# A change to a kernel

A Trainium2 kernel in raw Bass. Each change is traced through the code before it is run; then its result is given, and at the end why.

## The inputs

From the reference program:

~~~python
kernel_name = 'mk_gnn_preln_d2_gnn_r64_73597c'
_drawn_inputs = setup_inputs
def setup_inputs(seed: int=0):
    np.random.seed(seed)
    _w = jnp.asarray
    def _rec_inputs():
        import jax
        import jax.numpy as jnp
        _gk = jax.random.key(seed)
        x = -0.000202 + 1 * jax.random.normal(jax.random.fold_in(_gk, 1), (100000, 128), jnp.float32)
        src = jax.random.randint(jax.random.fold_in(_gk, 2), (50000,), 0, 100000, jnp.int32)
        dst = jax.random.randint(jax.random.fold_in(_gk, 3), (50000,), 0, 100000, jnp.int32)
        _o = jnp.argsort(dst, stable=True)
        src = src[_o]
        dst = dst[_o]
        edge_type_200 = jax.random.randint(jax.random.fold_in(_gk, 13), (50000,), 0, 200, jnp.int32)
        return (x, src, dst, edge_type_200)
    x, src, dst, edge_type_200 = _rec_inputs()
    def _L0_gnn_setup():
        import jax, jax.numpy as jnp
        import numpy as np
        N = 50000
        E = 500000
        R = 200
        DIN = 128
        DREL = 128
        DOUT = 128
        SLOPE = 0.01
        key = jax.random.key(seed)
        ks = jax.random.split(key, 6)
        x = jax.random.normal(ks[0], (N, DIN), dtype=jnp.float32)
        relation_embedding = jax.random.normal(ks[1], (R, DREL), dtype=jnp.float32)
        edge_index = jax.random.randint(ks[2], (2, E), 0, N, dtype=jnp.int32)
        edge_type = jax.random.randint(ks[3], (E,), 0, R, dtype=jnp.int32)
        W1 = jax.random.normal(ks[4], (2 * DIN + DREL, DOUT), dtype=jnp.float32) * 0.05
        b1 = jnp.zeros((DOUT,), dtype=jnp.float32)
        w2 = jax.random.normal(ks[5], (DOUT,), dtype=jnp.float32) * 0.05
        return {'x': x, 'relation_embedding': relation_embedding, 'W1': W1, 'b1': b1, 'w2': w2, 'edge_index': edge_index, 'edge_type': edge_type}
    _L0_gnn_all = _L0_gnn_setup()
    _L0_gnn_in = {k: v for k, v in _L0_gnn_all.items() if k in ('relation_embedding', 'W1', 'b1', 'w2')}
    del _L0_gnn_all
    def _L1_gnn_setup():
        import jax, jax.numpy as jnp
        import numpy as np
        N_NODES = 100000
        N_EDGES = 25000
        D_FEAT = 128
        key = jax.random.key(seed)
        k1, k2, k3 = jax.random.split(key, 3)
        feats = jax.random.normal(k1, (N_NODES, D_FEAT), dtype=jnp.float32)
        src = jax.random.randint(k2, (N_EDGES,), 0, N_NODES, dtype=jnp.int64)
        dst = jax.random.randint(k3, (N_EDGES,), 0, N_NODES, dtype=jnp.int64)
        return {'feats': feats, 'src': src, 'dst': dst}
    _L1_gnn_all = _L1_gnn_setup()
    _L1_gnn_in = {k: v for k, v in _L1_gnn_all.items() if k in ()}
    del _L1_gnn_all
    return {'x': x, 'src': src, 'dst': dst, 'edge_type_200': edge_type_200, 'L0_gnn_relation_embedding': _L0_gnn_in['relation_embedding'], 'L0_gnn_W1': _L0_gnn_in['W1'], 'L0_gnn_b1': _L0_gnn_in['b1'], 'L0_gnn_w2': _L0_gnn_in['w2']}
def setup_inputs(seed=0):
    import zlib
    import numpy as np
    out = dict(_drawn_inputs(seed))
    spreads = {'L0_gnn_b1': (0.0, 0.1)}
    factors = {'L0_gnn_w2': 6.054}
    for name, (base, spread) in spreads.items():
        noise = np.random.default_rng([zlib.crc32(name.encode()), seed]).standard_normal(out[name].shape)
        drawn = base * np.exp(spread * noise) if base else spread * noise
        out[name] = jnp.asarray(drawn.astype(out[name].dtype))
    for name, factor in factors.items():
        out[name] = (out[name] * factor).astype(out[name].dtype)
    return out
~~~

## The kernel

This version passes the check below. Parts that the changes do not touch are left out, as marked.

~~~python
import concourse.bass as bass
from concourse import mybir
from contextlib import ExitStack
P = 128
D = 128
GS = 16
BG = 4
NBLK = GS // BG
EPS = 1e-5
SLOPE = 0.01
FAR = float(2.0 ** 100)
SKIP = float(2 ** 20)
# ... lines 13 to 19 left out
        self.engine, self.semaphore, self.done = engine, semaphore, done
# ... lines 21 to 29 left out
def general_path(nc, ctx, sem, buffers, x, src_e, dst_e, typ_e, out):
# ... lines 31 to 33 left out
    N, T = x.shape[0], dst_e.shape[1] // P
    NP = -(-N // (GS * P)) * GS * P
    C = D + 1
# ... lines 37 to 44 left out
    cb, gathered, joined, ha = (flat(xe[:, 0, 2 * k:2 * k + 2, :], C) for k in (1, 2, 3, 4))
# ... lines 46 to 102 left out
    with nc.Block() as block:
        ready = sem("g_ready")
        @block.vector
        def _(dve):
# ... lines 107 to 109 left out
            v.memset(gathered, 0.0)
# ... lines 111 to 128 left out
    with nc.Block() as block:
# ... lines 130 to 143 left out
        def _(pool):
            last_row, last_rel = nc.gpsimd.to_reg(N - 1), nc.gpsimd.to_reg(R - 1)
            with nc.gpsimd.Fori(0, T) as t:
# ... lines 147 to 150 left out
                gather(gathered, relw_d, typ_i, last_rel, moved)
# ... lines 152 to 160 left out
        def _(dve):
            with nc.vector.Fori(0, T) as t:
# ... lines 163 to 173 left out
                chain.then(v.tensor_tensor(cb, y_p[:, 0, 0:C], gathered, ALU.add))
# ... lines 175 to 199 left out
    with nc.Block() as block:
# ... lines 201 to 211 left out
        def _(pool):
            last_row = nc.gpsimd.to_reg(N - 1)
            with nc.gpsimd.Fori(0, T) as t:
# ... lines 215 to 217 left out
                gather(gathered, sum_d, dst_i, last_row, moved)
# ... lines 219 to 226 left out
        def _(dve):
            with nc.vector.Fori(0, T) as t:
# ... lines 229 to 238 left out
                chain.then(v.tensor_tensor(joined, y_p[:, 0, 0:C], gathered, ALU.add))
# ... lines 240 to 254 left out
    def dense(name, a, sums, to, per, roots, arithmetic):
        walk, inner = sem(name), sem(name + "_dve")
        with nc.Block() as block:
            @block.sync
            def _(sp):
                def tile(t, n):
                    sp.wait_ge(walk, 49 * t + 1)
                    sp.dma_start(x_src[0:n, :], rows_of(a, t, n)).then_inc(walk, 16)
                    sp.dma_start(gathered[0:n, :], rows_of(sums, t, n)).then_inc(walk, 16)
# ... lines 264 to 292 left out
    def first_layer(chain, roots, t):
        chain.then(v.tensor_scalar(other, gathered[:, D:C], 0.5, None, ALU.max))
        chain.then(v.reciprocal(inverse, other))
        chain.then(v.tensor_scalar(h_src, gathered[:, 0:D], inverse, None, ALU.mult))
        chain.then(v.scalar_tensor_tensor(h_dst, h_src, SLOPE, h_src, ALU.mult, ALU.max))
        chain.then(v.tensor_tensor(x_dst, x_src, h_dst, ALU.add))
    dense("g_first", x, sum_d, mid_d, 5, None, first_layer)
    with nc.Block() as block:
# ... lines 301 to 312 left out
        def _(pool):
            last_row = nc.gpsimd.to_reg(N - 1)
            with nc.gpsimd.Fori(0, T) as t:
# ... lines 316 to 318 left out
                gather(gathered, agg_d, dst_i, last_row, moved)
# ... lines 320 to 327 left out
        def _(dve):
            with nc.vector.Fori(0, T) as t:
                chain = Chain(dve, inner, t, KGD)
                dve.wait_ge(walk, KG * t + 65)
                chain.then(v.tensor_copy(dst_f, dst_i))
                norm_relu(chain, ha[:, 0:D], x_src, roots, t, 0)
                v.memset(shift, 0.0).then_inc(walk, 1)
                dve.wait_ge(walk, KG * t + 67)
                chain.then(v.tensor_scalar(same, c_p[:, 0, 0:P], dst_f, None, ALU.is_equal))
                v.memset(shift, 0.0).then_inc(walk, 1)
                dve.wait_ge(walk, KG * t + 69)
                chain.then(v.tensor_tensor(joined, y_p[:, 0, 0:C], gathered, ALU.add))
                assert chain.n == KGD, chain.n
                v.memset(shift, 0.0).then_inc(walk, 1)
        @block.tensor
        def _(pe):
            with nc.tensor.Fori(0, T) as t:
                pe.wait_ge(walk, KG * t + 66)
                nc.tensor.transpose(c_p[:, 0, 0:P], dst_f.to_broadcast([P, P]), ident[:, :]).then_inc(walk, 1)
                pe.wait_ge(walk, KG * t + 68)
                nc.tensor.matmul(y_p[:, 0, 0:C], same, ha, start=True, stop=True).then_inc(walk, 1)
        @block.scalar
        def _(act):
            nc.scalar.preload_act_table_set("natural_log_exp_and_others")
            with nc.scalar.Fori(0, T) as t:
                roots.scalar_turn(act, t)
    def second_layer(chain, roots, t):
        norm_relu(chain, h_src, x_src, roots, t, 0)
        chain.then(v.tensor_scalar(other, gathered[:, D:C], 0.5, None, ALU.is_lt))
        chain.then(v.scalar_tensor_tensor(h_dst, h_src, other, gathered[:, 0:D], ALU.mult, ALU.add))
        chain.then(v.tensor_tensor(x_dst, x_src, h_dst, ALU.add))
    dense("g_second", mid_d, agg_d, out, NORM + 3, Roots("g_second", 1), second_layer)
UN = 3
UE = 2
NODES = UN * P
SLOTS = UE * P
QU = 4
XS = 13
XPRE = 5
HALF = 196
NIN = 6
XE = 16
CR = 32
TB = 2
LB = 8
SB_ = 8
LAG = 15
FOREIGN = 400.0
UG = 8
SPANS = ((0, 2), (1, 3), (3, 2), (4, 3), (6, 2))
UT = len(SPANS)
LB2 = 3
XE2 = 8
XS2 = 14
FIRST = (4, 2)
T_COUNT, T_CHAIN, T_WINDOW, T_APART = 60, 120, 150, 22
class Ring:
    def __init__(self, sem, name, slots, quantum):
        self.sems = [sem(f"{name}{s}") for s in range(slots)]
        self.slots, self.quantum = slots, quantum
    def of(self, n):
        return self.sems[n % self.slots]
    def count(self, n):
        return self.quantum * (n // self.slots + 1)
def gnn_two_layers(nc, x, src_e, dst_e, typ_e, rel, w1, b1, w2, out):
    f32, bf16, i32, u32 = mybir.dt.float32, mybir.dt.bfloat16, mybir.dt.int32, mybir.dt.uint32
    ALU, ACT, AX = mybir.AluOpType, mybir.ActivationFunctionType, mybir.AxisListType.X
    N = x.shape[0]
    W = dst_e.shape[1]
    EC = W // P
    R = rel.shape[0]
    RB = R - P
    RA = P - RB
    RC = 3 * RB - P
    C = D + 1
    NU = -(-N // NODES)
    NQ = -(-NU // QU)
    TC = 3
    TU = -(-NU // TC)
    assert TU * TC == NU and TU <= P and EC == 2 * HALF
    REST = N - (NU - 1) * NODES
    GROUPS = -(-N // P)
    NU2 = -(-GROUPS // UG)
    NG2 = NU2 * UG
    assert NU2 <= P and NG2 - 2 == GROUPS and NG2 - 2 == UN * NU - 1
    assert NU - (NQ - 1) * QU == 1 and P < REST < 2 * P
    tab_d = nc.dram_tensor("tab_d", (W, 3), f32, kind="Internal").ap()
    borders_d = nc.dram_tensor("borders_d", (NG2 + 8, 1), f32, kind="Internal").ap()
    scan_d = nc.dram_tensor("scan_d", (NU * UE, 4 * P), f32, kind="Internal").ap()
    place_d = nc.dram_tensor("place_d", (NU, SLOTS), bf16, kind="Internal").ap()
    types_d = nc.dram_tensor("types_d", (NU, SLOTS), bf16, kind="Internal").ap()
    x1_d = nc.dram_tensor("x1_d", (N, D), f32, kind="Internal").ap()
    ctx = ExitStack()
    with ctx:
        def sb(name, shape, dt):
            return ctx.enter_context(nc.sbuf_tensor(name, shape, dt))
        def pb(name, shape, dt):
            return ctx.enter_context(nc.psum_tensor(name, shape, dt))
        def sem(name):
            return ctx.enter_context(nc.semaphore(name))
        ident = sb("ident", [P, P], f32)
        row = sb("row", [P, SLOTS], bf16)
        col = sb("col", [P, 2], f32)
        gbase = sb("gbase", [P, TC, UE], f32)
        ones = sb("ones", [P, 1], f32)
        w1s = sb("w1s", [P, 3, D], f32)
        w1a = sb("w1a", [P, C], f32)
        w1b = sb("w1b", [P, C], f32)
        ub = sb("ub", [P, 1], f32)
# ... lines 437 to 441 left out
        idx2 = sb("idx2", [P, UT * NU2], u32)
        plc2 = sb("plc2", [P, UT * NU2], f32)
# ... lines 444 to 446 left out
        ends2, from2, wrong2 = small2[0:NU2, 15:24], small2[0:NU2, 24:30], small2[0:NU2, 30:36]
        minus2, at2 = small2[0:NU2, 36:41], small2[0:NU2, 41:46].bitcast(i32)
# ... lines 449 to 452 left out
        win2 = spare1[0:NU2, :].rearrange("p (c t) -> p c t", t=3)
        pl2, skip2, idf2 = (spare2[0:NU2, k * P:(k + 1) * P] for k in range(3))
        idx_t = sb("idx_t", [P, UE * NU], u32)
        plc_t = sb("plc_t", [P, UE * NU], f32)
        none_t = sb("none_t", [P, UN * NU], f32)
        xn = sb("xn", [P, XS, QU * UN, D], f32)
        xe = sb("xe", [P, XE, UE, D], f32)
# ... lines 460 to 475 left out
        LC = max(LB * (UN + UE), LB2 * (UG + UT + 1))
# ... lines 477 to 505 left out
        gathered = Ring(sem, "gathered", XE, 16 * UE)
# ... lines 507 to 523 left out
        def parts2_of(a, q):
            at = q * UG * P
            if q < NU2 - 1:
# ... lines 527 to 561 left out
        with ExitStack() as ctx1:
            block = ctx1.enter_context(nc.Block())
            @block.sync
            def _(sp):
                def first_x(q):
                    for rows_, g0, g1, np_ in parts_of(x, q):
                        sp.dma_start(xn[0:np_, q, g0:g1, :], rows_).then_inc(x_in.of(q), 16)
# ... lines 569 to 589 left out
            def _(pool):
# ... lines 591 to 618 left out
                for e in range(UE):
                    pool.wait_ge(k_idxc, e + 1)
                    for u in range(FIRST[e]):
                        j = e * TU + u
                        g.indirect_dma_start(out=xe[:, u, e, :], out_offset=None, in_=x,
                                             in_offset=bass.IndirectOffsetOnAxis(ap=idx_t[:, j:j + 1], axis=0),
                                             bounds_check=last_row, oob_is_err=False).then_inc(gathered.of(u), 16)
# ... lines 626 to 696 left out
                    steps.then(v.tensor_tensor(pl[:, k, 0, :], gwin[:, k, 0, :, 0], base[:, k, 0:1].to_broadcast([TU, P + 1]), ALU.subtract))
                    steps.then(v.tensor_scalar(limit[:, k:k + 1], pl[:, k, 0, P:P + 1], float(SLOTS), None, ALU.min))
                    steps.then(v.tensor_scalar(fo[:, k, 0, 0:P], pl[:, k, 0, 0:P], limit[:, k:k + 1], None, ALU.is_ge))
                    steps.then(v.tensor_reduce(nfo[:, k:k + 1], fo[:, k, 0, 0:P], AX, ALU.add))
                    steps.then(v.scalar_tensor_tensor(a1[:, k:k + 1], s0c[:, k:k + 1], float(P), nfo[:, k:k + 1], ALU.add, ALU.subtract))
                    steps.then(v.tensor_scalar(a1c[:, k:k + 1], a1[:, k:k + 1], float(W - P - 1), None, ALU.min))
                    v.tensor_copy(win_at[1][:, k:k + 1], a1c[:, k:k + 1]).then_inc(k_win[1], 1)
                def rows_of(e):
                    p, f = pl[:, :, e, 0:P], fo[:, :, e, 0:P]
                    v.scalar_tensor_tensor(half(idf, e), f, SKIP, gwin[:, :, e, 0:P, 1], ALU.mult, ALU.add).then_inc(k_idx, 1)
                    steps.then(v.scalar_tensor_tensor(half(far, e), f, SKIP, p, ALU.mult, ALU.add))
                    v.tensor_scalar(half(pq, e), half(far, e), FOREIGN, None, ALU.min).then_inc(k_plc, 1)
                def tables_of(e):
                    dve.wait_ge(k_plc, e + 1)
                    v.tensor_copy(half(plb, e), half(pq, e)).then_inc(k_places, 1)
                    v.tensor_copy(half(tyb, e), gwin[:, :, e, 0:P, 2]).then_inc(k_types, 1)
                rows_of(0)
                dve.wait_ge(k_idxT, 1)
                v.tensor_copy(idx_t[:, 0:TU], c_p[:, 0, 0:TU]).then_inc(k_idxc, 1)
                tables_of(0)
                for c, n in ((0, P), (1, RB)):
                    if c == 0:
                        dve.wait_ge(k_relw, 1)
                    steps.then(v.tensor_tensor(relw[0:n, c, 0:D], t_p[0:n, 1, c * P:c * P + D], b1b[0:n, :], ALU.add))
                    dot_w2(relw[0:n, c, D:C], relw[0:n, c, 0:D], n)
                for k in range(TC):
                    dve.wait_ge(k_winl[1][k], 16)
                steps.then(v.tensor_tensor(pl[:, :, 1, :], gwin[:, :, 1, :, 0], base[:, :, 1:2].to_broadcast([TU, TC, P + 1]), ALU.subtract))
                steps.then(v.tensor_scalar(fo[:, :, 1, :], pl[:, :, 1, :], float(SLOTS), None, ALU.is_ge))
                rows_of(1)
                v.tensor_scalar(over[:, 0, :], pl[:, :, 1, 0], 0.0, None, ALU.is_lt)
                steps.then(v.tensor_scalar(over[:, 1, :], pl[:, :, 1, P], float(SLOTS), None, ALU.is_lt))
                v.tensor_reduce(bad[0:TU, 1:2], over.rearrange("p j k -> p (j k)"), AX, ALU.add).then_inc(k_bad, 1)
                dve.wait_ge(k_idxT, UE)
                v.tensor_copy(idx_t[:, TU:2 * TU], c_p[:, 0, TU:2 * TU]).then_inc(k_idxc, 1)
                tables_of(1)
                v.tensor_copy(idx_t[:, 2 * TU:TC * TU], c_p[:, 0, 2 * TU:TC * TU])
                v.tensor_copy(idx_t[:, TC * TU:2 * TC * TU], c_p[:, 1, 0:TC * TU])
                dve.wait_ge(k_flag, 1)
                steps.then(v.tensor_scalar(badf, flag_p, 0.5, None, ALU.is_gt))
                v.tensor_copy(general2[0:1, 0:1], badf)
                v.tensor_copy(general[0:1, 0:1], badf).then_inc(k_ready, 1)
                dve.wait_ge(k_ready, 2)
        xe_g = part(4 * GS * D, start=0).rearrange("p (a b c) -> p a b c", a=4, c=D)
        ae_g, sel_g = (part(8 * D).rearrange("p (a b c) -> p a b c", a=2, c=D) for _ in range(2))
        rows_g = part(8 * P).rearrange("p (a b) -> p a b", b=P)
        tiny_g = part(12 * 2 * GS).rearrange("p (a b) -> p a b", b=2 * GS)
        general_buffers = (ident, w1a, w1s, ub, relw, R, t_p, c_p, y_p, xe_g, ae_g, sel_g, rows_g, tiny_g)
        flag = nc.values_load(general[0:1, 0:1], min_val=0, max_val=1, skip_runtime_bounds_check_because="the chip makes it 0 or 1")
        with nc.If(flag == 0), ExitStack() as ctx2:
# ... lines 747 to 753 stand in the diff
                    self.rstd0 = sem(f"rstd0_{n}")
                    self.rstd = sem(f"rstd_{n}")
                    self.nrm = sem(f"nrm_{n}")
                    self.sel = sem(f"sel_{n}")
                    self.y = sem(f"y_{n}")
                    self.x1 = sem(f"x1_{n}")
            L1, L2 = Layer(1), Layer(2)
            turns, s_own = sem("turns"), sem("own")
            stored = Ring(sem, "stored", XS2, 32)
            tables_in = Ring(sem, "tables_in", TB, 32)
            scn_in = Ring(sem, "scn_in", 2, 16)
            s_turn, s_ev, s_selT, s_oh, s_c, s_cs, s_lr = (sem(name) for name in ("turn", "ev", "selT", "oh", "c", "cs", "lr"))
            s_b, s_bT, s_d, s_w, s_sB, s_wT, s_al, s_soft = (sem(name) for name in ("b", "bT", "d", "w", "sB", "wT", "al", "soft"))
            def cut(sizes, most, total=NU):
                at, found = 0, []
                while at < total:
                    n = min(sizes[len(found)] if len(found) < len(sizes) else most, total - at)
                    found.append((at, at + n))
                    at += n
                return found
            def by_unit(batches):
# ... lines 775 to 781 stand in the diff
            def statistics_steps(batches, ahead):
# ... lines 783 to 789 stand in the diff
                        units.setdefault(min(done + 1 + i * (end - done) // (hi - lo), end), []).append(u)
                    ends[end] = j
                    done = end
                return units, ends
            for L, batches in ((L1, LNB), (L2, LNB2)):
                L.batches = batches
                L.units_at, L.batch_end = statistics_steps(batches, L.ahead)
                L.first_step = min(L.units_at)
            def column(u, e):
                return (UE * (u // TU) + e) * TU + u % TU
            def xs_of(u):
                return xn[:, u // QU % XS, u % QU * UN:(u % QU + 1) * UN, :]
            def xe_of(u):
                return xe[:, u % XE, :, :]
            def valid(u):
                return 0 <= u < NU
            xgroups = xn[:, :, :, :].rearrange("p a b d -> p (a b) d")
            etiles = xe[:, :, :, :].rearrange("p a b d -> p (a b) d")
            def xs2_of(u):
                at = QU * UN + UG * (u % XS2)
                return xgroups[:, at:at + UG, :]
            def xe2_of(u):
                k = u % XE2
                return etiles[:, UT * k:UT * (k + 1), :] if k < 6 else xgroups[:, UT * (k - 6):UT * (k - 5), :]
            def groups2(u):
# ... lines 815 to 823 stand in the diff
            @block.sync
            def _(sp):
                def load_x(q):
                    if q >= XS:
                        sp.wait_ge(stored.of(q - XS), stored.count(q - XS))
                    for rows_, g0, g1, np_ in parts_of(x, q):
                        sp.dma_start(xn[0:np_, q % XS, g0:g1, :], rows_).then_inc(x_in.of(q), 16)
                def load_x2(q):
                    at, per = UG * P * q, QU * NODES
                    for n in range(at // per, (min(at + UG * P, N) - 1) // per + 1):
                        sp.wait_ge(stored.of(n), stored.count(n))
                    if q < XS2:
                        for n in range(NQ - XS + UG * q // (QU * UN), NQ - XS + (UG * q + UG - 1) // (QU * UN) + 1):
                            sp.wait_ge(stored.of(n), stored.count(n))
                    else:
                        sp.wait_ge(stored.of(NQ + q - XS2), stored.count(NQ + q - XS2))
                    for rows_, g0, g1, np_ in parts2_of(x1_d, q):
                        sp.dma_start(xs2_of(q)[0:np_, g0:g1, :], rows_).then_inc(x_in.of(NQ + q), 16)
                def load_tables(q):
                    wait(sp, s_selT, QU // 2 * (q - TB + 1))
                    wait(sp, s_oh, q - TB + 1)
                    lo, hi = QU * q, min(QU * (q + 1), NU)
                    sp.sem_inc(turns, 1)
                    for to, table in ((plr, place_d), (tyr, types_d)):
                        sp.dma_start(to[:, q % TB, 0:(hi - lo) * SLOTS],
                                     table[lo:hi, :].rearrange("g s -> (g s)").partition_broadcast(P)
                                     ).then_inc(tables_in.of(q), 16)
                def load_scan(k):
                    lo, hi = SMB[k]
                    wait(sp, s_al, k - 1)
                    sp.dma_start(scn[0:UE * (hi - lo), k % 2, :, :].rearrange("g a b -> g (a b)"), scan_d[UE * lo:UE * hi, :]).then_inc(scn_in.of(k), 16)
                def store(q):
                    sp.wait_ge(L1.x1, min(QU // 2 * (q + 1), PAIRS))
                    for rows_, g0, g1, np_ in parts_of(x1_d, q):
                        sp.dma_start(rows_, xn[0:np_, q % XS, g0:g1, :]).then_inc(stored.of(q), 16)
                def store2(q):
                    sp.wait_ge(L2.x1, q + 1)
                    for rows_, g0, g1, np_ in parts2_of(out, q):
                        sp.dma_start(rows_, xs2_of(q)[0:np_, g0:g1, :]).then_inc(stored.of(NQ + q), 16)
                def load_ends2():
                    by = borders_d.rearrange("(r j) o -> r (j o)", j=UG)
                    last = NU2 - 1
                    sp.dma_start(ends2[0:last, 0:UG], by[0:last, :]).then_inc(k_moved2, 16)
                    sp.dma_start(ends2[0:last, UG:UG + 1], by[1:NU2, 0:1], allow_slow_non_contiguous=True).then_inc(k_moved2, 16)
                    sp.dma_start(ends2[last:NU2, 0:UG - 1], by[last:NU2, 0:UG - 1]).then_inc(k_moved2, 16)
                    for c in (UG - 1, UG):
                        sp.dma_start(ends2[last:NU2, c:c + 1], by[last:NU2, UG - 2:UG - 1]).then_inc(k_moved2, 16)
                sp.wait_ge(k_out, 32)
                for q in range(2):
                    load_tables(q)
                sp.wait_ge(k_relx, 1)
                sp.dma_start(relk[RB:P, 3, :], relx[0:RA, 0, :]).then_inc(k_relk, 16)
                sp.dma_start(relk[0:RB - RA, 4, :], relx[RA:RB, 0, :]).then_inc(k_relk, 16)
                sp.dma_start(relk[RB - RA:RC, 4, :], relx[0:RB, 1, :]).then_inc(k_relk, 16)
                for q in range(2, XPRE):
                    load_x(q)
                sp.wait_ge(k_scan, 1)
                sp.dma_start(scan_d.rearrange("(k p e) c -> p k (e c)", p=TU, e=UE),
                             mt.rearrange("p (k e) a s -> p k (e a s)", e=UE)).then_inc(k_out, 16)
                sp.wait_ge(k_out, 48)
                sp.wait_ge(k_relk, 48)
                load_scan(0)
                load_scan(1)
                behind, early = 6, 10
                for t in range(NQ + behind):
                    if t + 2 < NQ:
                        load_tables(t + 2)
                    if t + XPRE < NQ:
                        load_x(t + XPRE)
                    elif t + XPRE - NQ < early:
                        load_x2(t + XPRE - NQ)
                    if t % 2 == 0 and 2 <= t // 2 < len(SMB):
                        load_scan(t // 2)
                    if t >= behind:
                        store(t - behind)
                    if t == T_COUNT // QU - 8:
                        sp.dma_start(places1, place_d.rearrange("(k p) s -> p k s", p=TU)).then_inc(k_moved2, 16)
                    if t == T_COUNT // QU + 6:
                        sp.wait_ge(k_borders, 1)
                        sp.dma_start(borders_d[0:UN * NU, :].rearrange("(k p i) o -> p k (i o)", p=TU, i=UN), borders[:, :, :]
                                     ).then_inc(k_moved2, 16)
                    if t == T_COUNT // QU + 10:
                        sp.wait_ge(k_moved2, 32)
                        load_ends2()
                behind = 2
                for t in range(NU2 + behind):
                    if t + early < NU2:
                        load_x2(t + early)
                    if t >= behind:
                        store2(t - behind)
                for n in range(NQ + NU2 - XS2, NQ + NU2):
                    sp.wait_ge(stored.of(n), stored.count(n))
            @block.gpsimd
            def _(pool):
                last_row = nc.gpsimd.to_reg(N - 1)
# ... lines 919 to 924 stand in the diff
                        j = column(u, e)
                        nc.gpsimd.indirect_dma_start(out=xe_of(u)[:, e, :], out_offset=None, in_=x,
                                                     in_offset=bass.IndirectOffsetOnAxis(ap=idx_t[:, j:j + 1], axis=0),
                                                     bounds_check=last_row, oob_is_err=False
                                                     ).then_inc(gathered.of(u), 16)
                def gather2(u):
# ... lines 931 to 941 stand in the diff
                    else:
                        pool.wait_ge(k_rows2, k)
                    nc.gpsimd.indirect_dma_start(out=win2.rearrange("p c t -> p (c t)"), out_offset=None, in_=tab_d,
                                                 in_offset=bass.IndirectOffsetOnAxis(ap=at2[:, k:k + 1].bitcast(u32), axis=0)
                                                 ).then_inc(k_win2, 16)
                for u in range(NU):
                    if (u - T_WINDOW) % T_APART == 0 and 0 <= (u - T_WINDOW) // T_APART < UT:
                        window2((u - T_WINDOW) // T_APART)
                    gather(u)
                pool.wait_ge(s_c, NU)
                nc.gpsimd.iota(row2, pattern=[[1, 3 * P]], base=0, channel_multiplier=0, allow_small_or_imprecise_dtypes=True
                               ).then_inc(k_row2, 1)
                for n in range(NQ - XS, NQ):
                    pool.wait_ge(stored.of(n), stored.count(n))
                pool.wait_ge(L1.nrm, NU)
                pool.wait_ge(k_tables2, UT)
                for u in range(NU2):
                    gather2(u)
            spare = cs[:, :, :, :].rearrange("p a b c -> p (a b c)")
            WIDE = sum(n for g, n in SPANS) * P
            own2_ = spare[:, 0:3 * UG * D].rearrange("p (u g d) -> p u g d", u=3, d=D)
            edge2 = spare[:, 3 * UG * D:3 * (UG + UT) * D].rearrange("p (u e d) -> p u e d", u=3, d=D)
            sel2 = spare[:, 3 * (UG + UT) * D:3 * (UG + UT) * D + 2 * WIDE].rearrange("p (u s) -> p u s", u=2)
            sums2 = [y_p, c_p, t_p]
            @block.vector
            def _(dve):
                v = nc.vector
                def rel_parts():
                    for c, n, to in ((0, P, [relk[:, i, :] for i in range(3)]),
                                     (1, RB, [relk[0:RB, 3, :], relx[0:RB, 0, :], relx[0:RB, 1, :]])):
                        sm.then(v.tensor_copy(to[0], relw[0:n, c, :]))
                        sm.then(v.tensor_tensor(junk[0:n, :], relw[0:n, c, :], to[0], ALU.subtract))
                        sm.then(v.tensor_copy(to[1], junk[0:n, :]))
                        last = v.tensor_tensor(to[2], junk[0:n, :], to[1], ALU.subtract)
                        if c == 0:
                            sm.then(last)
                    last.then_inc(k_relx, 1)
                def scan_masks():
                    q = pq.rearrange("p k (e c) -> p (k e) c", c=P)
                    v.memset(mt[:, :, 2, 0:1], 0.0)
                    v.memset(mt[:, :, 3, P - 1:P], 0.0)
                    v.tensor_tensor(mt[:, :, 2, 1:P], q[:, :, 1:P], q[:, :, 0:P - 1], ALU.is_equal)
                    sm.then(v.tensor_tensor(mt[:, :, 3, 0:P - 1], q[:, :, 0:P - 1], q[:, :, 1:P], ALU.is_equal))
                    v.tensor_scalar(mt[:, :, 0:2, :], mt[:, :, 2:4, :], 1.0, FAR, ALU.subtract, ALU.mult).then_inc(k_scan, 1)
                def stats(s):
                    for u in L1.units_at.get(s, ()):
                        j = LN_OF[u]
                        n = u // QU
                        if u % QU == 0:
                            dve.wait_ge(x_in.of(n), x_in.count(n))
                        dve.wait_ge(gathered.of(u), gathered.count(u))
                        at = u - LNB[j][0]
                        if at % 2 == 0:
                            two_rows(j, UN * at, xn[:, n % XS, u % QU * UN:u % QU * UN + 2, :])
                        else:
                            two_rows(j, UN * at - 1, xn[:, n % XS, u % QU * UN - 1:u % QU * UN + 1, :])
                            two_rows(j, UN * at + 1, xn[:, n % XS, u % QU * UN + 1:u % QU * UN + 3, :])
                        if at % 2 == 0 and u == NU - 1:
                            two_rows(j, UN * at + 2, xn[:, n % XS, u % QU * UN + 2:u % QU * UN + 4, :])
                        last = two_rows(j, LB * UN + UE * at, xe_of(u))
                        if u == LNB[j][1] - 1:
                            ln.mark(last)
                def stats2(s):
                    for u in L2.units_at.get(s, ()):
                        j = LN2_OF[u]
                        at = u - LNB2[j][0]
# ... lines 1008 to 1014 stand in the diff
                        if tiles2(u) == UT:
                            last = two_rows(j, c + UT - 1, xe2_of(u)[:, 0:UT:UT - 1, :])
                        if u == LNB2[j][1] - 1:
                            ln.mark(last)
                def two_rows(j, c, rows_):
                    return v.bn_stats(st[:, j % 2, c:c + 2, :].rearrange("p c t -> p (c t)"), rows_.rearrange("p r d -> p d r"))
                def variances(L, s):
                    j = L.batch_end.get(s)
                    if j is None:
                        return
                    ln.settle()
                    wait(dve, L.rstd, j)
                    v.tensor_scalar(var[:, :], st[:, j % 2, :, 2], 1.0 / D, EPS, ALU.mult, ALU.add).then_inc(L.var, 1)
                def ln_piece(L, s, piece):
                    j = L.batch_end.get(s - 1)
                    if j is None:
                        return
                    t0, t1 = (tiny[:, c, :] for c in range(2))
                    r = rstd[:, j % 2, :]
                    lo, hi = L.batches[j]
                    if piece == 0:
                        dve.wait_ge(L.rstd0, j + 1)
                        ln.mark(v.tensor_tensor(t0, var[:, :], rstd0[:, :], ALU.mult))
                    if piece == 1:
                        ln.settle()
                        ln.mark(v.scalar_tensor_tensor(t1, t0, -0.5, rstd0[:, :], ALU.mult, ALU.mult))
                    if piece == 2:
                        ln.settle()
                        if j >= 2:
                            dve.wait_ge(L.nrm, L.batches[j - 2][1])
                        ln.mark(v.scalar_tensor_tensor(r, t1, 1.5, rstd0[:, :], ALU.add, ALU.mult))
                    if piece == 3 and L is L2:
                        ln.settle()
                        k = min(UG * hi, UN * NU) - UG * lo
                        ln.mark(v.tensor_tensor(r[:, 0:k], r[:, 0:k], none_t[:, UG * lo:UG * lo + k], ALU.mult))
                    if piece == 4:
                        ln.settle()
                        v.scalar_tensor_tensor(nbias[:, j % 2, :], st[:, j % 2, :, 1], -1.0, r, ALU.mult, ALU.mult).then_inc(L.rstd, 1)
                mF, mB, d, w, sF, sB = (soft[:, c, :] for c in range(6))
                def softmax_piece(s, piece):
                    after = {0: 1, 1: 2, 2: 3, 3: 4, 4: 5, 5: 6, 6: 7}[piece]
                    k = SM_END.get(s - after)
                    if k is None:
                        return
                    lo, hi = SMB[k]
                    n = UE * (hi - lo)
                    reset = scn[0:n, k % 2, :, :]
                    if piece == 0:
                        dve.wait_ge(s_cs, hi)
                        wait(dve, s_bT, k)
                        b = cs[:, lo % CR:lo % CR + hi - lo, :, D]
                        v.scalar_tensor_tensor(sc[:, 0:n].rearrange("p (u e) -> p u e", e=UE), b, SLOPE, b, ALU.mult, ALU.max).then_inc(s_b, 1)
                    if piece == 1:
                        dve.wait_ge(scn_in.of(k), scn_in.count(k))
# ... lines 1069 to 1089 left out
                def places(i):
                    if not 0 <= i < PAIRS:
                        return
                    q, n = 2 * i // QU, min(2, NU - 2 * i)
                    if 2 * i % QU == 0:
                        dve.wait_ge(tables_in.of(q), tables_in.count(q))
# ... lines 1096 to 1102 left out
                def kinds(q):
                    if not 0 <= q < NQ:
                        return
                    dve.wait_ge(tables_in.of(q), tables_in.count(q))
                    wait(dve, s_c, QU * (q - 1))
                    n = min(QU, NU - QU * q) * SLOTS
# ... lines 1109 to 1124 left out
                def select2(u):
# ... lines 1126 to 1129 left out
                    for k in range(tiles2(u)):
                        j, n = NU2 * k + u, SPANS[k][1] * P
# ... lines 1132 to 1135 left out
                def second_borders(s):
# ... lines 1137 to 1158 left out
                    if 0 <= k < UT:
                        v.tensor_scalar(minus2[:, k:k + 1], col[0:NU2, 0:1], -float(UG * P), -float(SPANS[k][0] * P), ALU.mult, ALU.add)
                    if 1 <= k < UT:
# ... lines 1162 to 1164 left out
                    if k == UT:
                        b.settle()
                        v.tensor_copy(at2[:, :], from2[:, 0:UT]).then_inc(k_borders, 1)
                        b.mark(v.tensor_scalar(from2[:, UT:UT + 1], from2[:, UT - 1:UT], float(P), None, ALU.add))
                    if UT < k <= 2 * UT:
                        i = k - UT
                        at = SPANS[i][0] if i < UT else UG
# ... lines 1172 to 1174 left out
                    if k == 2 * UT + 1:
                        b.settle()
                        v.tensor_reduce(wrong2[:, UT:UT + 1], wrong2[:, 0:UT], AX, ALU.add).then_inc(k_borders, 1)
                    if k == 2 * UT + 5:
                        dve.wait_ge(k_flag2, 1)
                        b.mark(v.tensor_scalar(wrong2[0:1, 0:1], b_p[0:1, 2 * P:2 * P + 1], 0.5, None, ALU.is_gt))
                    if k == 2 * UT + 6:
                        b.settle()
                        b.mark(v.tensor_copy(general2[0:1, 0:1], wrong2[0:1, 0:1]))
                def second_tables(s):
                    k, at = divmod(s - T_WINDOW, T_APART)
                    if not 0 <= k < UT:
# ... lines 1187 to 1197 left out
                    if at == 6:
                        dve.wait_ge(k_rows2T, k + 1)
                        v.tensor_copy(plc2[:, NU2 * k:NU2 * (k + 1)], b_p[:, 0:NU2])
                    if at == 7:
                        v.tensor_copy(idx2[:, NU2 * k:NU2 * (k + 1)], b_p[:, P:P + NU2]).then_inc(k_tables2, 1)
                def pair_of(i):
                    n = min(2, NU - 2 * i)
# ... lines 1205 to 1236 left out
                for s in range(L1.first_step, NU + LAG + 3):
# ... lines 1238 to 1261 left out
                for s in range(L2.first_step, NU2 + 1):
# ... lines 1263 to 1272 left out
            def _(act):
# ... lines 1274 to 1295 left out
                def norm2(u):
# ... lines 1297 to 1299 left out
                    if u == LNB2[j][0]:
                        act.wait_ge(L2.rstd, j + 1)
                    at = u - LNB2[j][0]
# ... lines 1303 to 1306 left out
                    for e in range(tiles2(u)):
                        c = LB2 * UG + (UT + 1) * at + (e if e < UT - 1 else UT)
# ... lines 1309 to 1335 left out
                for s in range(L1.first_step, NU + LAG + 2):
# ... lines 1337 to 1339 left out
                    norm(s + L1.ahead)
# ... lines 1341 to 1344 left out
                for s in range(L2.first_step, NU2):
                    if s - 1 in L2.batch_end:
                        roots(L2, L2.batch_end[s - 1])
                    norm2(s + L2.ahead)
            @block.tensor
            def _(pe):
# ... lines 1351 to 1364 left out
                def messages(u):
# ... lines 1366 to 1370 left out
                    for e in range(UE):
# ... lines 1372 to 1375 left out
                        for part_ in range(3):
                            mm(to, ot[:, u // QU % 2, 0, edges], relk[:, part_, :], start=False, stop=False)
# ... lines 1378 to 1380 left out
                def aggregate(u):
# ... lines 1382 to 1387 left out
                    of = [cs[:, u % CR, e, :] for e in range(UE)]
                    mm(y[:, 0:width], one[:, 0, 0:P], of[0], start=True, stop=True, skip_group_check=True)
                    mm(y[:, width:2 * width], one[:, 0, P:2 * P], of[0], start=True, stop=False, skip_group_check=True)
                    mm(y[:, width:2 * width], one[:, 1, 0:P], of[1], start=False, stop=True, skip_group_check=True)
                    mm(y[:, 2 * width:3 * width], one[:, 1, P:2 * P], of[1], start=True, stop=True, skip_group_check=True
                       ).then_inc(L1.y, 1)
                def aggregate2(u):
# ... lines 1395 to 1403 left out
                    for k in range(tiles2(u)):
                        first, n = SPANS[k]
                        for g in range(first, first + n):
                            if g < groups2(u):
                                shared = k + 1 < tiles2(u) and g == SPANS[k + 1][0]
# ... lines 1409 to 1412 left out
                def rows_to_tables2(k):
                    pe.wait_ge(k_rows2, k + 1)
                    tr(b_p[:, 0:NU2], pl2, ident[0:NU2, 0:NU2])
                    tr(b_p[:, P:P + NU2], idf2, ident[0:NU2, 0:NU2]).then_inc(k_rows2T, 1)
                def flag2_sum():
                    pe.wait_ge(k_borders, 3)
                    mm(b_p[0:1, 2 * P:2 * P + 1], wrong2[:, UT:UT + 1], ones[0:NU2, :], start=True, stop=True).then_inc(k_flag2, 1)
# ... lines 1420 to 1424 left out
                def weights_to_columns(k):
# ... lines 1426 to 1428 left out
                    for c, a in enumerate((soft[:, 3, :], soft[:, 5, :])):
                        last = tr(s_p[:, P + n * c:P + n * (c + 1)], a[0:n, :], ident[0:n, 0:n])
                    last.then_inc(s_wT, 1)
                for s in range(L1.first_step, NU + LAG + 1):
# ... lines 1433 to 1439 left out
                    if s == T_CHAIN + 2 * UT + 3:
                        flag2_sum()
                    k, at = divmod(s - T_WINDOW, T_APART)
                    if 0 <= k < UT and at == 4:
                        rows_to_tables2(k)
                for u in range(NU2):
                    aggregate2(u)
        with nc.Else():
            with nc.Block() as block:
                @block.sync
                def _(sp):
                    for q in range(2):
                        sp.wait_ge(x_in.of(q), x_in.count(q))
                    for u in range(max(FIRST)):
                        sp.wait_ge(gathered.of(u), 16 * sum(u < n for n in FIRST))
# ... lines 1455 to 1475 left out
def kernel(x, src, dst, edge_type_200, L0_gnn_relation_embedding, L0_gnn_W1, L0_gnn_b1, L0_gnn_w2):
# ... lines 1477 to 1482 left out
    def padded(a, end):
        return np.concatenate([a, np.full(width - n_edges, end, a.dtype)]).reshape(1, width)
# ... lines 1485 to 1492 left out
~~~

## The check

Each version is built for the chip and then run in the instruction-level simulator with its race detector on. The run must end, and the outputs must be finite and agree with the reference within bounds. A version can fail by a data race, a semaphore race, a deadlock, NaN or inf, wrong values, a read of memory that it has not written, or a refusal by the build. The simulator fills memory that was never written with NaN and refuses most reads of bytes that still belong to an earlier tile.

## Change 1, to the kernel above

~~~diff
--- before.py
+++ after.py
@@ -747,7 +747,7 @@
             class Layer:
                 def __init__(self, n):
                     self.n = n
-                    self.ahead = 2
+                    self.ahead = 3 - n
                     self.dve = sem(f"dve_{n}")
                     self.var = sem(f"var_{n}")
                     self.ln = sem(f"ln_{n}")
@@ -775,7 +775,7 @@
                 return {u: j for j, (lo, hi) in enumerate(batches) for u in range(lo, hi)}
             LNB, SMB = cut((2, 2, 4, 4) + 30 * (LB,) + (4, 2, 2, 1), LB), cut((), SB_)
             LN_OF, SM_OF = by_unit(LNB), by_unit(SMB)
-            LNB2 = cut((1, 1, 2) + 30 * (LB2,) + (2, 1, 1), LB2, NU2)
+            LNB2 = cut((1, 1, 2) + 28 * (LB2,) + (2, 2, 2, 1, 1, 1, 1), LB2, NU2)
             LN2_OF = by_unit(LNB2)
             SM_END = {hi - 1: k for k, (lo, hi) in enumerate(SMB)}
             PAIRS = -(-NU // 2)
@@ -783,7 +783,7 @@
                 units, ends = {}, {}
                 done = None
                 for j, (lo, hi) in enumerate(batches):
-                    end = lo - ahead - 2
+                    end = lo - ahead - (1 if hi == NU2 else 2)
                     if done is None:
                         done = end - (hi - lo)
                     for i, u in enumerate(range(lo, hi)):
@@ -815,9 +815,14 @@
                 return UG if u < NU2 - 1 else UG - 2
             def tiles2(u):
                 return UT if u < NU2 - 1 else UT - 1
-            def landed2(u):
-                first_layer = 16 * UE * len(range(u % XE2, NU, XE))
-                return first_layer + 16 * (UT * (u // XE2) + tiles2(u))
+            HEAD = 2
+            def sem2(u, part_):
+                return gathered.sems[2 * (u % XE2) + part_]
+            def landed2(u, part_):
+                first_layer = 16 * UE * len(range(2 * (u % XE2) + part_, NU, XE))
+                if part_ == 0:
+                    return first_layer + 16 * HEAD * (u // XE2 + 1)
+                return first_layer + 16 * (3 * (u // XE2) + tiles2(u) - HEAD)
             def valid2(u):
                 return 0 <= u < NU2
             block = ctx2.enter_context(nc.Block())
@@ -919,6 +924,8 @@
                 def gather(u):
                     wait(pool, L1.nrm, u - XE + 1)
                     pool.sem_inc(turns, 1)
+                    if u >= 2:
+                        pool.wait_ge(gathered.of(u - 2), gathered.count(u - 2))
                     for e in range(UE):
                         if u < FIRST[e]:
                             continue
@@ -931,11 +938,13 @@
                     wait(pool, L2.nrm, u - XE2 + 1)
                     pool.sem_inc(turns, 1)
                     for k in range(tiles2(u)):
+                        if u and k in (0, HEAD):
+                            pool.wait_ge(sem2(u - 1, k // HEAD), landed2(u - 1, k // HEAD))
                         j = NU2 * k + u
                         nc.gpsimd.indirect_dma_start(out=xe2_of(u)[:, k, :], out_offset=None, in_=x1_d,
                                                      in_offset=bass.IndirectOffsetOnAxis(ap=idx2[:, j:j + 1], axis=0),
                                                      bounds_check=last_row, oob_is_err=False
-                                                     ).then_inc(gathered.sems[u % XE2], 16)
+                                                     ).then_inc(sem2(u, int(k >= HEAD)), 16)
                 def window2(k):
                     if k == 0:
                         pool.wait_ge(k_borders, 2)
@@ -1008,7 +1017,8 @@
                         dve.wait_ge(x_in.of(NQ + u), x_in.count(NQ + u))
                         for g in range(0, groups2(u), 2):
                             two_rows(j, UG * at + g, xs2_of(u)[:, g:g + 2, :])
-                        dve.wait_ge(gathered.sems[u % XE2], landed2(u))
+                        for part_ in range(2):
+                            dve.wait_ge(sem2(u, part_), landed2(u, part_))
                         c = LB2 * UG + (UT + 1) * at
                         for e in (0, 2):
                             last = two_rows(j, c + e, xe2_of(u)[:, e:e + 2, :])
~~~

### Trace

1. Hunks in order.
 - `Layer.ahead`: 2 becomes `3 - n`, so L1 keeps 2 and L2 gets 1. It touches the step schedule only.
 - `LNB2`: the tail of the batch list changes, which sets the `rstd`/`nbias`/`st` parity slots.
 - `statistics_steps`: the lag is 1 instead of 2 for a batch with `hi == NU2`.
 - `sem2`, `landed2`: the second layer's gathers use all 16 `gathered` semaphores, two per unit.
 - `gather`: Pool waits for unit u-2.
 - `gather2`: Pool waits for the matching part of unit u-1, and increments go to `sem2`.
 - `stats2`: two waits replace one.

2. Sizes. N = 100000 and NODES = 384, so NU = 261 and NQ = 66. GROUPS = 782 and UG = 8, so NU2 = 98. The old batches give 4 + 90 + 4 = 98. The new ones give 4 + 28*3 = 88, then 2+2+2+1+1+1+1 = 10, again 98. The batches are 38, j = 0..37. The tail is (88,90), (90,92), (92,94), (94,95), (95,96), (96,97), (97,98). None exceeds LB2 = 3, so the `st` columns stay in range.

3. Does `hi == NU2` also catch a first-layer batch, since the same function serves both? L1 borders are 2, 4, 8, 12, then 12 + 8k: 92 and 100. The value 98 does not occur, so L1's schedule is unchanged.

4. L2 steps with ahead 1: `end = lo - 3`.
 - Batch 0: end -3, u = 0 at -3. Batch 1: end -2. Batch 2 = (2,4): end -1, both units at -1. Batch 3 = (4,7): end 1, units at 0, 0, 1. `first_step` is -3.
 - Middle (85,88): end 82. Then (88,90): end 85, units at 83 and 84.
 - Last: (92,94) end 89, (94,95) end 91, (95,96) 92, (96,97) 93, (97,98) `97 - 1 - 1` = 95, with u = 97 at min(94, 95) = 94.
 All ends differ, so `ends[end] = j` loses none. Ends on consecutive steps also stand at the beginning of both lists.

5. Is the last batch's root ready when its norm runs? `variances` runs on VectorE at 95 and the pieces at 96. ScalarE at s = 96 has `if s - 1 in L2.batch_end: roots(...)` before `norm2(s + L2.ahead)`, which is norm2(97). The root precedes the norm in program order, and `act.wait_ge(L2.rstd, j + 1)` holds the norm until piece 4. The vector loop reaches 98 and the scalar loop 97, so both steps exist. Norms cover s = -1..96, hence u = 0..97.

6. Can step 96 close a cycle? Piece 2 for j = 37 waits `L2.nrm >= batches[35][1]` = 96, so norm2(95), on ScalarE at step 94. Piece 0 needs roots(37) at scalar step 96, after norm2(96) at step 95. norm2(96) needs rstd 37, which batch 36 gave at vector step 94. `own2_` and `edge2` have three slots, so norm2(96) can reuse unit 93's; the wait line is left out. Unit 93 needs nothing of batch 37. The vector order inside a step (1263-1272) is left out, but at step 96 only work on unit 97's normalised rows could need the pending root, and the loop bound `NU2 + 1` leaves steps 97 and 98 for it. No cycle appears in the printed lines.

7. Are the parity slots safe? `rstd[j % 2]` is rewritten after the `L.nrm` wait for batch j-2, and `nbias` follows it in the same queue, past the same wait. `st[j % 2]` for j = 37 is written at 94. Its earlier reader, piece 4 of j = 35 (end 92), runs at 93, and `wait(dve, L.rstd, j)` for j = 36, in `variances` at 93, covers it before that write. `var` is overwritten after `wait(dve, L.rstd, j)`. For j = 0, 1 of L2 the first-layer readers of `rstd`, `nbias` and `var` are done: stats2(0) waits for gathers issued after `pool.wait_ge(L1.nrm, NU)`. Closed for these.

8. The mark and settle: u = 97 marks at 94 and variances settles at 95, with batch 36's pieces at 94 between or around. A mark one step before its settle also arose for old batch (96,97): previous end 90, unit at 91, end 92. `ln.settle()` on a later mark covers earlier work of that chain if its count is cumulative; the class body is left out. The shape is one that already occurs, and `ln.settle()` stands directly before the `st` read.

9. Semaphore bases. 261 = 16*16 + 5, so sems 0-4 see 17 first-layer units and 5-15 see 16. `range(2 * (u % XE2) + part_, NU, XE)` gives the length 17 for index 0..4 and 16 otherwise, times 32. Index 2*7 + 1 = 15 is the last, within 16. The early FIRST gathers and the remaining ones in `gather` together give 32 per unit.

10. Second-layer counts. `int(k >= HEAD)` puts k = 0, 1 in part 0 and k = 2, 3, 4 in part 1.
 - u = 0: 544 + 32 = 576 on sem 0; 544 + 48 on sem 1.
 - u = 45 (class 5): sem 10 has 512 + 32*6; sem 11 has 512 + 16*(15 + 3) = 800, six units of three tiles.
 - u = 97 (class 1, u//8 = 12): part 1 has 16*(36 + 2) on sem 3, and tiles2(97) = 4 gives tail 2. Part 0 has 16*2*13.
 Every target equals the sum issued through u.

11. Could another unit's increments meet a wait early? The Trainium skill's page on DMA warns that two DMAs in flight sharing a semaphore can satisfy an intermediate value. Each wait here asks for the full total, so every share must be in. The next user, u+8, is issued after `wait(pool, L2.nrm, u - XE2 + 1)`, so after norm2(u), which follows stats2(u)'s two waits. The first-layer total is complete before gather2(0), by L1.nrm = NU.

12. New Pool waits. gather(2) waits sem 0 for 32, supplied by e = 0 and e = 1 from FIRST = (4, 2). gather(4) waits unit 2 for 32: one early tile plus one issued by gather(2). gather(260) waits unit 258, already issued. In gather2, u = 1, k = 0 waits sem 0 at 576, and k = 2 waits sem 1 at 592; all of unit 0 was issued. The waits name only earlier DMAs of the same queue, already started, so Pool cannot block itself. Less prefetch costs time only.

13. Data reads. stats2 reads tiles 0-1, 2-3 and `0:UT:UT - 1` (0 and 4). Both parts are awaited before the first. norm2 reads after the rstd chain. Slots in `etiles` and `xgroups` are unchanged, and every printed use of `landed2` passes two arguments.

14. Does prefetch starve? stats2 of a full batch's hi-1 runs at step hi-6 at latest and needs gather2(hi-1), which waits nrm >= hi-8, that is norm2(hi-9) at scalar step hi-10. For u = 97 at step 94, norm2(89) at scalar step 88 suffices. No hang.

15. Weighing. The riskiest new element is the shared `gathered` semaphores with split totals, closed by the full-count `landed2` together with the L2.nrm wait in gather2. Second is the tightened last batch, closed by roots preceding norm2 at step 96. What remains open is the left-out order inside the vector step. The forecast is a pass.

Verdict before the run: it passes the check (chance of passing: 86 in 100).

### Result

The version passed the check.

## Why change 1 passed

A near version failed with a semaphore race:

~~~text
SemaphoreRace: Pool (I-1900) waits for semaphore $165 gathered4 >= 16, which can be met by Pool (I-1893) (incremented it to 16) and also by Pool (I-1894) (incremented it to 32): on hardware the wait may pass after either.
~~~

From that version to this one (the hunks that bear on the fault; 5 others are left out):

~~~diff
--- before.py
+++ after.py
@@ -817,7 +816,12 @@
             def tiles2(u):
                 return UT if u < NU2 - 1 else UT - 1
-            def landed2(u):
-                first_layer = 16 * UE * len(range(u % XE2, NU, XE))
-                return first_layer + 16 * (UT * (u // XE2) + tiles2(u))
+            HEAD = 2
+            def sem2(u, part_):
+                return gathered.sems[2 * (u % XE2) + part_]
+            def landed2(u, part_):
+                first_layer = 16 * UE * len(range(2 * (u % XE2) + part_, NU, XE))
+                if part_ == 0:
+                    return first_layer + 16 * HEAD * (u // XE2 + 1)
+                return first_layer + 16 * (3 * (u // XE2) + tiles2(u) - HEAD)
             def valid2(u):
                 return 0 <= u < NU2
@@ -921,10 +925,9 @@
                     wait(pool, L1.nrm, u - XE + 1)
                     pool.sem_inc(turns, 1)
+                    if u >= 2:
+                        pool.wait_ge(gathered.of(u - 2), gathered.count(u - 2))
                     for e in range(UE):
                         if u < FIRST[e]:
                             continue
-                        v, at = divmod(UE * u + e - FLIGHT, UE)
-                        if v >= max(FIRST):
-                            pool.wait_ge(gathered.of(v), gathered.count(v) - 16 * (UE - 1 - at))
                         j = column(u, e)
                         nc.gpsimd.indirect_dma_start(out=xe_of(u)[:, e, :], out_offset=None, in_=x,
@@ -932,21 +935,15 @@
                                                      bounds_check=last_row, oob_is_err=False
                                                      ).then_inc(gathered.of(u), 16)
-                order2 = [(u, k) for u in range(NU2) for k in range(tiles2(u))]
-                place2 = {tile: n for n, tile in enumerate(order2)}
-                def in_flight2(u, k):
-                    n = place2[u, k] - FLIGHT
-                    if n >= 0:
-                        v, at = order2[n]
-                        pool.wait_ge(gathered.sems[v % XE2], landed2(v) - 16 * (tiles2(v) - 1 - at))
                 def gather2(u):
                     wait(pool, L2.nrm, u - XE2 + 1)
                     pool.sem_inc(turns, 1)
                     for k in range(tiles2(u)):
-                        in_flight2(u, k)
+                        if u and k in (0, HEAD):
+                            pool.wait_ge(sem2(u - 1, k // HEAD), landed2(u - 1, k // HEAD))
                         j = NU2 * k + u
                         nc.gpsimd.indirect_dma_start(out=xe2_of(u)[:, k, :], out_offset=None, in_=x1_d,
                                                      in_offset=bass.IndirectOffsetOnAxis(ap=idx2[:, j:j + 1], axis=0),
                                                      bounds_check=last_row, oob_is_err=False
-                                                     ).then_inc(gathered.sems[u % XE2], 16)
+                                                     ).then_inc(sem2(u, int(k >= HEAD)), 16)
                 def window2(k):
                     if k == 0:
~~~

The easiest place to break was Pool's throttle on gathers. It now waits on semaphores that several gathers in flight increment. The rule, from the message and the Trainium skill's DMA page: when two DMAs in flight share a semaphore, a wait proves that a given one has landed only if each increment that it does not count is ordered after the wait or after the increments that it counts.

The near version waited for `gathered.count(v) - 16 * (UE - 1 - at)`. For unit 4 at its first tile that is 32 - 16 = 16 on `gathered4`. Both tiles of unit 4 add 16 there, and the message names I-1893 and I-1894 as either able to meet I-1900. Its second-layer `in_flight2` also subtracts 16 per missing tile; the message does not name that wait.

This version waits for `gathered.count(u - 2)`, which both tiles must supply. In the second layer `sem2` gives each part its own semaphore and `landed2` is that part's full total: 576 and 592 for unit 0, 800 for the tail of unit 45. Refill cannot help early, because `wait(pool, L2.nrm, u - XE2 + 1)` holds unit u+8 until unit u is normalised, after both `stats2` waits. Every new Pool wait names gathers already issued on the same queue, so these waits do not make Pool block itself.

The trace in hindsight. Step 11 decided it: full totals, with reuse held back by `L2.nrm`; steps 9, 10 and 12 supply the counts, and all recount correctly. Step 6 rested on left-out vector-step order and an unseen wait on the three-slot rows, and step 8 on the unseen class behind `ln.settle()`. The pass settles both doubts for the simulator: neither a hang nor a race came from the shorter lag of the last batch. Nothing of this is shown on a chip.

To carry over. When a change throttles DMAs by waiting on a semaphore that several of them increment, check that each increment that a wait does not count is ordered after that wait or after the increments that it counts; otherwise wait for the full sum or split the semaphore.
